# A change to a kernel

A Trainium2 kernel in raw Bass. Each change is traced through the code before it is run; then its result is given, and at the end why.

## The inputs

From the reference program:

~~~python
kernel_name = 'mk_decoder_preln_d1_seqx_r4_3f988f'
~~~

The reference program's inputs, by name, type and shape:

~~~text
x: float32 [4, 512, 512]
ctx_1024: float32 [4, 512, 256]
L0_attn_Wq: float32 [512, 512]
L0_attn_Wk: float32 [512, 512]
L0_attn_Wv: float32 [512, 512]
L0_attn_Wo: float32 [512, 512]
L0_xattn_Wq: float32 [128, 256]
L0_xattn_bq: float32 [128]
L0_xattn_Wk: float32 [128, 256]
L0_xattn_bk: float32 [128]
L0_ffn_gate_W_packed: int32 [4096, 256]
L0_ffn_gate_scales: float32 [4096, 16]
L0_ffn_up_W_packed: int32 [4096, 256]
L0_ffn_up_scales: float32 [4096, 16]
L0_ffn_down_W_packed: int32 [512, 2048]
L0_ffn_down_scales: float32 [512, 128]
~~~

## The kernel

This version passes the check below. Parts that the changes do not touch are left out, as marked.

~~~python
from contextlib import ExitStack
import numpy as np
import concourse.bass as bass
from concourse import mybir
F32 = mybir.dt.float32
F16 = mybir.dt.float16
I32 = mybir.dt.int32
U32 = mybir.dt.uint32
I16 = mybir.dt.int16
U8 = mybir.dt.uint8
ALU = mybir.AluOpType
ACT = mybir.ActivationFunctionType
AX = mybir.AxisListType
RMAX = bass.bass_isa.ReduceOp.max
P = 128
B, T, D = 4, 512, 512
HEADS, DH = 16, 32
C, DX = 256, 128
F = 4096
QBLOCK = 32
TT = T // P
KT = D // P
HG = HEADS // 4
UNITS = HG * TT
# ... lines 25 to 39 left out
        self.eng, self.sem, self.base, self.per, self.k = eng, sem, base, per, 0
# ... lines 41 to 47 left out
def decoder_layer(nc, x, ctx_1024, Wq, Wk, Wv, Wo, xWq, xbq, xWk, xbk, gate_p, gate_s, up_p, up_s, down_p, down_s, out):
    with ExitStack() as ctx:
        def sem(name):
            return ctx.enter_context(nc.semaphore(name))
# ... lines 52 to 57 left out
        qk_dram = nc.dram_tensor("qk_dram", (2, 2, D, T), F16, kind="Internal").ap()
        g_dram = nc.dram_tensor("g_dram", (P, 7, 2, 4, P), F16, kind="Internal").ap()
        wd_dram = nc.dram_tensor("wd_dram", (P, 2, 2, D), F16, kind="Internal").ap()
        xt_dram = nc.dram_tensor("xt_dram", (4, P, 2, 2, T), F16, kind="Internal").ap()
        xf_dram = nc.dram_tensor("xf_dram", (B, P, 2 * KT * T), F16, kind="Internal").ap()
        bank = [psum(f"bank{i}", [P, 512], F32) for i in range(8)]
# ... lines 64 to 70 left out
        def sb(name, shape, dt):
            return first.enter_context(nc.sbuf_tensor(name, shape, dt))
        w_split = sb("w_split", [P, 4, 2, KT, D], F16)
        prob = sb("prob", [P, 2, 4, T], F32)
        qk = sb("qk", [P, 4, 2, T], F16)
        xt = sb("xt", [P, 2, KT, T], F16)
        c_in = sb("c_in", [P, TT, C], F32)
        stack = sb("stack", [P, 2, HEADS, T], F16)
# ... lines 79 to 83 left out
        o_t = sb("o_t", [P, 2, HG, T], F16)
        att_t = sb("att_t", [P, 2, KT, T], F16)
# ... lines 86 to 89 left out
        pk_16 = sb("pk_16", [P, 6, C], F16)
# ... lines 91 to 94 left out
        r_col = sb("r_col", [P, 2, 4], F32)
        r_den = sb("r_den", [P, 2, P], F32)
        e_zero = sb("e_zero", [P, 2, 4], F32)
        v_zero = sb("v_zero", [P, 2, P], F32)
        ident = sb("ident", [P, P], F32)
        ident16 = sb("ident16", [P, P], F16)
# ... lines 101 to 103 left out
        t_in = [r.bitcast(F16).rearrange("p o (a t) -> p o a t", a=2) for r in (V[:], prob[:, 0])]
        t_pairs = [r.bitcast(F16).rearrange("p o (a t) -> p o a t", a=2) for r in (v_beyond[:, 0:2], prob_t[:, 1, 2:4])]
# ... lines 106 to 114 left out
        def split_pair(raw, ops, cols):
            return raw[:, 0:ops * cols * P].bitcast(F16).rearrange("p (o a c n) -> p o a c n", o=ops, a=2, c=cols)
        first_g = [(split_pair(t_a, 2, 3), split_pair(t_b, 1, 3), split_pair(prob_f32, 4, 3)),
                   (split_pair(t_a, 2, 1), split_pair(t_a[:, 2 * P:], 1, 1), split_pair(prob_f32, 4, 1))]
        first_wd = t_b.bitcast(F16).rearrange("p (a r d) -> p a r d", a=2, r=2)
# ... lines 120 to 145 left out
        G[0] = sb2("G0", [P, 7, 2, 4, P], F16)
        Wd[0] = sb2("Wd0", [P, 2, 2, D], F16)
        w_sum = sb2("w_sum", [P, 4, 3, P], F32)
        Wd[1] = sb2("Wd1", [P, 2, 2, D], F16)
        Wd[2] = sb2("Wd2", [P, 2, 2, D], F16)
        hid = sb2("hid", [P, 2, 2, 2, 2, T], F16)
# ... lines 152 to 157 left out
        xs[0] = sb2("xs0", [P, 7, 2, 2, T], F16)
        c11 = [sb2(f"c11_{x}", [P, T], F32) for x in range(2)]
        G[1] = sb2("G1", [P, 7, 2, 4, P], F16)
# ... lines 161 to 165 left out
        xs[1] = sb2("xs1", [P, 7, 2, 2, T], F16)
        G[2] = sb2("G2", [P, 7, 2, 4, P], F16)
# ... lines 168 to 175 left out
        st_full, st_out, st_scaled = (sem(n) for n in ("st_full", "st_out", "st_scaled"))
        sg_stored, su_stored, sd_stored = (sem(n) for n in ("sg_stored", "su_stored", "sd_stored"))
        xw_full, xw_done = sem("xw_full"), sem("xw_done")
        ln_step = [sem(f"ln{i}_step") for i in range(3)]
        ln_done = [sem(f"ln{i}_done") for i in range(3)]
        spread_full = [sem(f"spread{i}_full") for i in range(3)]
        spread_hi = [sem(f"spread{i}_hi") for i in range(3)]
        spread_lo = [sem(f"spread{i}_lo") for i in range(3)]
        qkv_full, qk_hi, qk_lo, v_out = (sem(n) for n in ("qkv_full", "qk_hi", "qk_lo", "v_out"))
        vb_full, vb_out, e_zero_done, v_zero_done = (sem(n) for n in ("vb_full", "vb_out", "e_zero_done", "v_zero_done"))
        stacked = [sem(f"stacked{i}") for i in range(4)]
        s_full, max_done, shift_done, exp_done = (sem(n) for n in ("s_full", "max_done", "shift_done", "exp_done"))
        qk_in, t_full = [sem(f"qk_in{i}") for i in range(4)], sem("t_full")
        pt_act, pt_dve, av_done, o_done, o_hi, o_lo = (sem(n) for n in ("pt_act", "pt_dve", "av_done", "o_done", "o_hi", "o_lo"))
        den_done, rcol_done, r_full, rden_out = (sem(n) for n in ("den_done", "rcol_done", "r_full", "rden_out"))
        wo_full, x1_done, mix_full, x2_done = (sem(n) for n in ("wo_full", "x1_done", "mix_full", "x2_done"))
        ct_full, ct_done, qkx_full, qkx_done = (sem(n) for n in ("ct_full", "ct_done", "qkx_full", "qkx_done"))
        en_full, en_max, en_exp, en_step, att_full, att_hi, att_lo = (
            sem(n) for n in ("en_full", "en_max", "en_exp", "en_step", "att_full", "att_hi", "att_lo"))
        pk_conv, pk_full, pk_out0, pk_out1, pk_stored = (sem(n) for n in ("pk_conv", "pk_full", "pk_out0", "pk_out1", "pk_stored"))
        xf_stored = sem("xf_stored")
        in_pk, in_xs = [sem("in_pk0"), sem("in_pk1")], [sem("in_xs0"), sem("in_xs1")]
        dq_step, dq_full, dq_sum, dq_hi = (sem(n) for n in ("dq_step", "dq_full", "dq_sum", "dq_hi"))
        ge_lo, uo_lo, wd_lo = sem("ge_lo"), sem("uo_lo"), sem("wd_lo")
        t_step, t_hi = [sem("t_step0"), sem("t_step1")], [sem("t_hi0"), sem("t_hi1")]
        sums_in, sums_step, sums_stored = [sem("sums_in0"), sem("sums_in1")], sem("sums_step"), sem("sums_stored")
        first_stored, first_in = sem("first_stored"), sem("first_in")
        prod, c_copied, comb, c22_out = (sem(n) for n in ("prod", "c_copied", "comb", "c22_out"))
        gel_out, int_out, hid_hi, hid_lo, down_done, acc_out = (
            sem(n) for n in ("gel_out", "int_out", "hid_hi", "hid_lo", "down_done", "acc_out"))
        out_stored, passed = sem("out_stored"), sem("passed")
        W_PARTS = 2 * KT + 2
        LN_PARTS = 2 * TT + 3 + 9 + TT
# ... lines 209 to 215 stand in the diff
            return sum(copied_by_act(v) for v in range(UNITS)) * n + sum(copied_by_act(v) for v in range(u + 1))
# ... lines 217 to 231 stand in the diff
                        return (pt_act, act_copies(n, u) - mine + j + 1) if j < mine else (pt_dve, vector_copies(n, u) - 3 + j)
            r, half = next((r, half) for r in range(HG) for half in range(2) if slot == pack_slot(r, half))
            return (pk_out0, pk_out1)[half], n * (NB // B) + r + 1
        AHEAD = 4
        CONTEXT_BANK = (6, 4, 5, 7)
        AT_RECIP, AT_DIVIDE = 9, 12
        AT_SUMS, AT_TURNED, AT_RECIPROCALS = 1, 3, 2
        AT_OUT = 0
        def beyond_units(n, u):
            return n * HG * (TT - 1) + u // TT * (TT - 1) + min(u % TT + 1, TT - 1)
        def alone(eng, sem, value):
            eng.wait_ge(sem, value)
            eng.sem_inc(passed, 1)
        def walk(body):
            def run(eng):
                for n in range(B):
                    body(n, n == B - 1)
            return run
        A11, A12, A22, S1, S2, S3, S4 = range(7)
        B11, B21, B22, T1, T2, T3, T4 = range(7)
        B12 = T4
        M1, M2, M3, M4, M5, M6, M7 = range(7)
# ... lines 254 to 257 left out
        BANK_Z, BANK_Y = 2, 3
# ... lines 259 to 261 left out
        XS_AT = (tuple(range(7)), (4, 5, 2, 3, 0, 1, 6))
# ... lines 263 to 275 left out
        def first_piece(half, which, a):
            cols = first_full.rearrange("p i (c r n) -> p i c r n", c=3, r=2)
            at = slice(0, 3) if half == 0 else slice(0, 1)
            if which == 3:
                return first_wd[:, a], first_full[:, :, 256:HALF]
            src = (cols[:, :, at, 0, :], cols[:, 1:2, at, 1, :], first_sum[:, :, at, :])[which]
            return first_g[half][which][:, :, a], src
        def piece(slot, half, which, a):
            if which == 3:
                return Wd[slot][:, a], w_full[:, :, 256:HALF]
            cols = w_full[:].rearrange("p i (c r n) -> p i c r n", c=3, r=2)
            at = slice(0, 3) if half == 0 else 3
            at_full = slice(0, 3) if half == 0 else 0
            if which == 0:
                return G[slot][:, A11:A22, a, at, :], cols[:, :, at_full, 0, :]
            if which == 1:
                return G[slot][:, A22, a, at, :], cols[:, 1, at_full, 1, :]
            return G[slot][:, S1:, a, at, :], w_sum[:, :, at_full, :]
# ... lines 294 to 337 left out
        def _(sp):
            sp.sem_inc(xf_stored, 16)
            sp.dma_start(X[:, 0:TT, :], x[0].rearrange("(t p) d -> p t d", p=P)).then_inc(ld_x0, 16)
            for i, src in enumerate((gate_s, up_s)):
                sp.dma_start(gs_in[:, i], src.rearrange("(p j) k -> p j k", p=P)).then_inc(ld_s, 16)
            sp.dma_start(ds_in[:], down_s.rearrange("(t p) k -> p t k", p=P)).then_inc(ld_s, 16)
            for w, src in enumerate((Wq, Wk, Wv, Wo)):
                sp.dma_start(w_raw[:, w], src.rearrange("(k p) n -> p k n", p=P)).then_inc(ld_w[w], 16)
            for i, (w, bv) in enumerate(((xWq, xbq), (xWk, xbk))):
# ... lines 347 to 355 left out
            def load_packed(nb):
                at = lambda rows: rows[nb] if isinstance(nb, int) else rows[bass.ds(nb, 1)]
                for i, src in enumerate((gate_p, up_p)):
                    rows = at(src.rearrange("(n p r) w -> n p r w", p=P, r=2))
                    rows = rows if isinstance(nb, int) else rows.rearrange("a p r w -> p (a r) w")
                    sp.dma_start(pk_in[:, 2 * i:2 * i + 2, :], rows).then_inc(ld_pk, 16)
                cols = at(down_p.rearrange("(t p) (n w) -> n p t w", p=P, w=P))
                cols = cols if isinstance(nb, int) else cols.rearrange("a p t w -> p (a t) w")
                sp.dma_start(pk_in[:, 4:6, :].rearrange("p a (b w) -> p (a b) w", w=P), cols).then_inc(ld_pk, 16)
            def store_sums(h):
                sp.wait_ge(sums_step, SUM_STEPS * h + SUM_STEPS)
                for i, src in enumerate((t_pairs[h][:, 0], t_pairs[h][:, 1], t_in[h][:, 0], t_in[h][:, 2])):
                    sp.dma_start(xt_dram[i][:, :, h, :], src).then_inc(sums_stored, 16)
            def stack_heads(n, groups, weights=None):
                def fetch(g):
                    c, which = g // 2, g % 2
                    sp.wait_ge(qk_in[g % 4], n * 32 + 16 * (g // 4) + 16)
                    for part in range(4):
                        hl = part % 2 if which == 0 else part // 2
                        sp.dma_start(stack[32 * part:32 * part + 32, which, 4 * c:4 * c + 4, :],
                                     qk_dram[which, hl, P * c:P * c + P, :].rearrange("(j d) t -> d j t", d=DH)).then_inc(stacked[g % 4], 16)
                for g in groups:
                    c, which = g // 2, g % 2
                    sp.wait_ge(qk_lo, n * 2 * HG + g + 1)
# ... lines 380 to 408 left out
            def load_half(hb, slot, ready):
                sp.dma_start(pk_in2[:, slot], packed_t[bass.ds(hb, 1)].rearrange("a p c -> p (a c)")).then_inc(in_pk[ready], 16)
                rows = scale_t[bass.ds(hb, 1)]
                sp.dma_start(sc_in[:, slot], bass.AP(rows.tensor, rows.offset, [[HALF, 8], [0, 16], [1, HALF]])).then_inc(in_pk[ready], 16)
# ... lines 413 to 417 left out
            def load_first_packed(half):
                sp.wait_ge(av_done, (half + 1) * UNITS)
                sp.dma_start(first_packed, packed_t[half]).then_inc(in_pk[half], 16)
            def store_first(half):
                sp.wait_ge((ge_lo, wd_lo)[half], 1)
                at = slice(0, 3) if half == 0 else slice(3, 4)
                for ops, src in zip((slice(A11, A22), slice(A22, S1), slice(S1, 7)), first_g[half]):
                    sp.dma_start(g_dram[:, ops, :, at, :], src).then_inc(first_stored, 16)
                if half == 1:
                    sp.dma_start(wd_dram, first_wd).then_inc(first_stored, 16)
            def load_first(hg):
                ops = slice(2 * hg, min(2 * hg + 2, 7))
                sp.dma_start(G[0][:, ops], g_dram[:, ops]).then_inc(first_in, 16)
                if hg == HG - 1:
# ... lines 432 to 437 left out
            def group_scored(hg):
                sp.wait_ge(s_full, (B - 1) * ROWS + (hg + 1) * ROWS // HG)
            def load_for_sums(h):
                for at, (b, nib) in enumerate(((1, 0), (0, 0), (1, 1), (0, 1))):
                    half = xf_dram[b].rearrange("p (a c i t) -> p a c i t", a=2, c=2, i=2)
                    sp.dma_start(t_in[h][:, at], half[:, :, h, nib, :]).then_inc(sums_in[h], 16)
# ... lines 444 to 447 left out
            def body(n, last):
                first_nb = n * (NB // B)
                if last:
                    sp.wait_ge(sd_stored, 16 * NB)
                    sp.wait_ge(v_out, B * TT)
# ... lines 453 to 489 left out
                if n == B - 2:
                    sp.wait_ge(xf_stored, 16 * 3)
                    sp.wait_ge(av_done, (n + 1) * UNITS)
# ... lines 493 to 495 left out
                if not last:
                    stack_heads(n + 1, range(2 * HG))
# ... lines 498 to 521 left out
        def _(pool):
# ... lines 523 to 527 left out
            nc.gpsimd.affine_select(out=ident[:], in_=ones[:, 0:P], compare_op=ALU.is_equal, fill=0.0, base=0,
                                    pattern=[[-1, P]], channel_multiplier=1).then_inc(const_done, 1)
            nc.gpsimd.affine_select(out=ident16[:], in_=ones[:, 0:P], compare_op=ALU.is_equal, fill=0.0, base=0,
# ... lines 531 to 535 left out
            def scaled(nb, half, nib):
# ... lines 537 to 543 left out
                ins = nc.gpsimd.tensor_tensor(full[:, nib], code[:, nib].bitcast(F16), scales, ALU.mult)
# ... lines 545 to 589 left out
            def convert(nb, r, a):
                if a == 0:
                    if r > 0:
                        pool.wait_ge(pk_full, 2 * nb)
                    alone(pool, ld_pk, (nb + 1) * 48)
                nc.gpsimd.tensor_copy(pk_16[:, a], pk_in[:, a].bitcast(U8).rearrange("p (c four) -> p c four", four=4)[:, :, 0]).then_inc(pk_conv, 1)
            def shift(n, u, j):
                pool.wait_ge(max_done, n * ROWS + 4 * u + j + 1)
                if u >= 2:
                    pool.wait_ge(exp_done, n * ROWS + 4 * (u - 2) + j + 1)
                    pool.wait_ge(e_zero_done, beyond_units(n, u - 2))
                nc.gpsimd.tensor_tensor(nmx[:, u % 2, j:j + 1], zero[:], mx[:, u % 2, j:j + 1], ALU.subtract).then_inc(shift_done, 1)
            def masked_values(n, u):
                hg, i = u // TT, u % TT
                if u >= 2:
                    pool.wait_ge(av_done, n * UNITS + u - 1)
# ... lines 606 to 608 left out
                nc.gpsimd.tensor_tensor(v_zero[:, u % 2].rearrange("p (j d) -> p j d", j=4),
                                        v_beyond[:, i, P * hg:P * hg + P].rearrange("p (j d) -> p j d", j=4),
                                        e_zero[:, u % 2, :].unsqueeze(2).to_broadcast([P, 4, DH]), ALU.mult).then_inc(v_zero_done, 1)
            def out_tail(n, hg):
                pool.wait_ge(o_hi, n * HG + hg + 1)
                nc.gpsimd.tensor_tensor(o_t[:, 1, hg, :], o_sum[:], o_t[:, 0, hg, :], ALU.subtract).then_inc(o_lo, 1)
            def sum_part(h, step):
                x = lambda at, a: t_in[h][:, at, a]
# ... lines 617 to 619 left out
                if step == 0:
                    pool.wait_ge(av_done, (B - 1) * UNITS)
# ... lines 622 to 645 left out
                for which in pieces(1):
                    tail(1, 1, which)
                corner(1, 0)
                corner(1, 1)
                for step in range(6):
                    operand_part(pool, nc.gpsimd, 1, step)
                pool.wait_ge(t_step[0], 6)
                for step in range(6, T_STEPS):
                    operand_part(pool, nc.gpsimd, 1, step)
            def body(n, last):
                for u in range(UNITS):
                    r, i = u // TT, u % TT
                    for j in range(4):
                        shift(n, u, j)
                        if j == 1 and u > 0 and i > 0:
                            masked_values(n, u - 1)
                        if j > 0 and i > 1:
                            convert(n * (NB // B) + r, r, 3 * i + j - 7)
                        if j == 3 and i == 2 and r > 0:
                            out_tail(n, r - 1)
                if n < B - 2:
                    first_weights(n)
                if n == B - 2:
                    for h in range(2):
                        for step in range(SUM_STEPS):
                            if (h, step) == (0, 7):
                                pool.wait_ge(ln_done[1], (n + 1) * TT)
                            sum_part(h, step)
                if last:
                    closing()
            walk(body)(pool)
            def gate_up(m, early, late):
                if early is not None:
                    weight_sums(*early)
# ... lines 680 to 696 left out
        def _(pe):
# ... lines 698 to 701 left out
            def spread(st, n, banks):
                for k in range(KT):
                    for t in range(TT):
# ... lines 705 to 708 left out
                        mm = pe.transpose(bank[banks + k][:, P * t:P * t + P], src, ident[:])
                    mm.then_inc(spread_full[st], 1)
            def qkv(n, groups):
                for g in groups:
                    bk = bank[g % 4 if g < 11 else 6]
# ... lines 714 to 722 left out
                    for k in range(KT):
                        if opening and g < 2:
                            pe.wait_ge(w_lo, KT * g + k + 1)
                        if g < 8:
                            w, c = g % 2, g // 2
                            mm = three(bk[:], lambda a: w_split[:, w, a, k, P * c:P * c + P], lambda a: xt[:, a, k, :], k == 0, k == KT - 1)
                        else:
                            t = 11 - g
                            mm = three(bk[:], lambda a: xt[:, a, k, P * t:P * t + P], lambda a: w_split[:, 2, a, k, :], k == 0, k == KT - 1)
                    mm.then_inc(qkv_full, 1)
            def scores(n, u, j):
# ... lines 734 to 737 left out
                if u > 0:
                    pe.wait_ge(exp_done, n * ROWS + 4 * (u - 1) + j + 1)
                elif j == 2:
                    pe.wait_ge(v_out, n * TT + 3)
# ... lines 742 to 746 left out
            def turn(n, u, j):
                i, slot = u % TT, turn_slot(4 * u + j)
                pe.wait_ge(exp_done, n * ROWS + 4 * u + j + 1)
                if slot < 3:
                    pe.wait_ge(att_lo, n * KT + (2, 3, 4)[slot])
                if slot >= 3:
                    pe.wait_ge(*turn_read(n, slot - 3))
                for k in range(wide[i] // P):
                    mm = pe.transpose(turn_bank(slot)[:, P * k:P * k + P], prob[:, u % 2, j, P * k:P * k + P], ident[:])
                mm.then_inc(t_full, 1)
            def values(n, u):
# ... lines 758 to 767 stand in the diff
                    pe.wait_ge(v_zero_done, beyond_units(n, u))
                for k in range(blocks + (i < TT - 1)):
                    for j in range(4):
                        h = 4 * hg + j
                        lhs, rhs = (V[:, k, DH * h:DH * h + DH], prob_t[:, u % 2, j, P * k:P * k + P]) if k < blocks else \
                                   (v_zero[:, u % 2, DH * j:DH * j + DH], ident[:])
# ... lines 774 to 784 stand in the diff
                pe.wait_ge(pk_out0, (n + 1) * (NB // B))
                pe.wait_ge(pk_out1, (n + 1) * (NB // B))
                for t in range(TT):
                    for k in range(KT):
                        mm = three(bank[4 + t][:], lambda a: o_t[:, a, k, P * t:P * t + P], lambda a: w_split[:, 3, a, k, :], k == 0, k == KT - 1)
                    mm.then_inc(wo_full, 1)
            def mix(n):
                pe.wait_ge(spread_lo[1], n * KT + KT)
                pe.wait_ge(att_lo, n * KT + KT)
                for t in range(TT):
                    for k in range(KT):
                        mm = three(bank[4 + t][:], lambda a: o_t[:, a, k, P * t:P * t + P], lambda a: att_t[:, a, k, :], k == 0, k == KT - 1)
                    mm.then_inc(mix_full, 1)
            def context_in(n):
                pe.wait_ge(ld_ctx, n * 16 + 16)
                for cc in range(2):
                    for t in range(TT):
                        mm = pe.transpose(bank[4 + cc][:, P * t:P * t + P], c_in[:, t, P * cc:P * cc + P], ident[:])
                    mm.then_inc(ct_full, 1)
            def context_qk(n):
                pe.wait_ge(ct_done, n * 2 + 2)
                for i in range(2):
                    for cc in range(2):
                        mm = pe.matmul(bank[6 + i][:], xw_t[:, cc, i, :], c_t[:, cc, :], start=(cc == 0), stop=(cc == 1))
                    mm.then_inc(qkx_full, 1)
            def value_sum(n, m):
                pe.wait_ge(v_out, n * TT + m + 1)
                if m == 0:
                    pe.wait_ge(qk_lo, n * 8 + 8)
                else:
                    pe.wait_ge(vb_out, n * (TT - 1) + m)
                pe.matmul(bank[3][:], mask[:, 0:P], V[:, TT - 1 - m, :], start=True, stop=True).then_inc(vb_full, 1)
            def energies(n):
                pe.wait_ge(qkx_done, n * 2 + 2)
                for m in range(TT):
                    pe.matmul(bank[4 + m][:], qk_x[:, 0, P * m:P * m + P], qk_x[:, 1, :], start=True, stop=True).then_inc(en_full, 1)
            def context_out(n, pieces):
                pe.wait_ge(en_step, n * 5 + 5)
                for k in pieces:
# ... lines 824 to 841 stand in the diff
                if (x, which) == (0, M2):
                    pe.wait_ge(ge_lo, nb + 1)
                    if again:
                        pe.wait_ge(gel_out, 4 * m)
                elif (x, which) == (1, M2):
                    pe.wait_ge(uo_lo, nb + 1)
                    if again:
                        pe.wait_ge(int_out, 4 * m - 1)
                elif which == M5 and (x == 1 or again):
                    pe.wait_ge(comb, 4 * m + 2 if x == 1 else 4 * m)
                elif which == M3 and (x == 1 or again):
# ... lines 853 to 861 left out
                if isinstance(m, int) and m in (0, 2) and x == 0:
                    if which == M2 and m == 0:
                        pe.wait_ge(in_xs[0], 16 * 7)
                        pe.wait_ge(first_in, 16 * (HG + 1))
# ... lines 866 to 872 left out
                at = x if which in (M2, M1, M4, M7) else BANK_Z if which == M3 else BANK_Y
                onto = which in (M1, M4, M7, M6)
                for h in range(2):
                    mm = three(bank[at][:], lambda a: G[slot][:, op_w, a, 2 * x + h, :], lambda a: xs[pair][:, XS_AT[pair][op_x], a, h, :],
                               h == 0 and not onto, h == 1, onto)
                mm.then_inc(prod, 1)
            def products(m, part, pair, slot, nb):
                for x, which in ORDER[part]:
                    product(m, x, which, pair, slot, nb)
            def down(w, pair, beta, slots, nbs):
# ... lines 883 to 895 left out
                for t in range(TT):
                    for r in range(2):
                        mm = three(bank[4 + t][:], lambda a: hid[:, beta, 1, r, a, P * t:P * t + P], lambda a: Wd[slots[1]][:, a, r, :], False, r == 1)
                    mm.then_inc(down_done, 1)
# ... lines 900 to 908 left out
            def turn_scales(groups):
                for g in groups:
                    if g >= 4:
                        pe.wait_ge(st_out, g - 3)
                    for e in range(4):
                        o = bank[4 + g % 4][0:16, P * e:P * e + P] if g < 16 else bank[4][:, P * e:P * e + P]
                        mm = pe.transpose(o, gs_in[:, g // 8, 8 * (g % 8 // 2) + 2 * e + g % 2, :] if g < 16 else ds_in[:, e, :], ident[:])
                    mm.then_inc(st_full, 1)
            def turn_context_weights():
                pe.wait_ge(ld_small, 64)
                pe.wait_ge(st_out, 17)
                for cc in range(2):
                    for i in range(2):
                        mm = pe.transpose(bank[5][:, 256 * cc + P * i:256 * cc + P * i + P], xw[:, i, P * cc:P * cc + P], ident[:])
                mm.then_inc(xw_full, 1)
# ... lines 924 to 976 left out
                    scores(n + 1, 0, AHEAD - 1)
                    qkv(n + 1, (11,))
            pe.wait_ge(const_done, 3)
            pe.wait_ge(ld_s, 48)
            turn_scales(range(6))
            pe.wait_ge(ln_done[0], TT)
            spread(0, 0, 0)
            turn_scales(range(6, 17))
            between(-1, False, True)
            def body(n, last):
                for u in range(UNITS):
# ... lines 988 to 1006 stand in the diff
            walk(body)(pe)
            over_groups(group)(pe)
        @block.scalar
        def _(act):
            def spread_heads(st, n, banks):
                for k in range(KT):
                    act.wait_ge(spread_full[st], n * KT + k + 1)
                    nc.scalar.activation(spread_to(st, n, 0, k), bank[banks + k][:], ACT.Copy, scale=XF if st == 2 else XS).then_inc(spread_hi[st], 1)
            def qkv_heads(n, groups):
                for g in groups:
                    act.wait_ge(qkv_full, n * 12 + g + 1)
# ... lines 1018 to 1023 left out
                    else:
# ... lines 1025 to 1028 left out
                        nc.scalar.copy(V[:, 11 - g, :], bank[g % 4 if g < 11 else 6][:]).then_inc(v_out, 1)
            def exp(n, u, j):
                i = u % TT
                act.wait_ge(shift_done, n * ROWS + 4 * u + j + 1)
                if u >= 2:
                    act.wait_ge(t_full, n * ROWS + 4 * (u - 2) + j + 1)
                nc.scalar.activation(prob[:, u % 2, j, 0:wide[i]], bank[j][:, 0:wide[i]], ACT.Exp,
                                     bias=nmx[:, u % 2, j:j + 1], accum_out=den[:, u % 2, j:j + 1]).then_inc(exp_done, 1)
            def exp_zero(n, u):
                if u >= 2:
                    act.wait_ge(den_done, beyond_units(n, u - 2))
                    act.wait_ge(v_zero_done, beyond_units(n, u - 2))
                act.wait_ge(shift_done, n * ROWS + 4 * u + 4)
                nc.scalar.activation(e_zero[:, u % 2, :], nmx[:, u % 2, :], ACT.Exp).then_inc(e_zero_done, 1)
            def turned(n, u, j):
                i = u % TT
                act.wait_ge(t_full, n * ROWS + 4 * u + j + 1)
                if u >= 2:
                    act.wait_ge(av_done, n * UNITS + u - 1)
                nc.scalar.copy(prob_t[:, u % 2, j, 0:wide[i]], turn_bank(turn_slot(4 * u + j))[:, 0:wide[i]]).then_inc(pt_act, 1)
            def recip_out(n, u):
# ... lines 1050 to 1056 stand in the diff
                    act.wait_ge(xf_stored, n * 16 + 16)
                nc.scalar.copy(o_t[:, 0, hg, :], o_sum[:]).then_inc(o_hi, 1)
            def repacked(n, r):
                nb = n * (NB // B) + r
                act.wait_ge(pk_full, 2 * nb + 1)
                act.wait_ge(sd_stored, 16 * NB)
                if r > 0:
                    act.wait_ge(pk_stored, 32 * nb)
                nc.scalar.copy(pk_t[:, 0], turn_bank(pack_slot(r, 0))[:].bitcast(F16)[:, 0:HALF]).then_inc(pk_out0, 1)
            def context_in(n):
                for cc in range(2):
                    act.wait_ge(ct_full, n * 2 + cc + 1)
                    nc.scalar.copy(c_t[:, cc, :], bank[4 + cc][:]).then_inc(ct_done, 1)
# ... lines 1070 to 1080 left out
            def value_sum_out(n):
                act.wait_ge(vb_full, n * (TT - 1) + 1)
                nc.scalar.copy(v_beyond[:, TT - 2, :], bank[3][:]).then_inc(vb_out, 1)
            def context_heads(n, pieces):
                for k in pieces:
                    act.wait_ge(att_full, n * KT + k + 1)
                    nc.scalar.copy(att_t[:, 0, k, :], bank[CONTEXT_BANK[k]][:]).then_inc(att_hi, 1)
            def heads(nb, half, slot, after=None):
                if after is not None:
                    act.wait_ge(prod, after)
                for which in pieces(half):
                    weights_whole(act, nb, half, which)
                    dst, src = piece(slot, half, which, 0)
                    nc.scalar.copy(dst, src).then_inc(dq_hi, 1)
            def operand_head(h, i):
                act.wait_ge(t_step[h], T_HI[i])
                nc.scalar.copy(xs[1][:, XS_AT[1][(T1, T2, T3, T4)[i]], 0, h, :], t_sum[:, h, (0, 1, 0, 1)[i]]).then_inc(t_hi[h], 1)
            def copy(m, x, which):
                act.wait_ge(prod, product_done(m, x, which))
                if not isinstance(m, int) or m > 0:
                    if which == M5:
                        act.wait_ge(c22_out, 2 * m - 1 + x)
                    else:
                        act.wait_ge((int_out, hid_lo)[x], 4 * m - 3 + {M2: 0, M1: 3, M4: 1}[which])
                dst = {M2: c11, M1: c12, M4: c22, M5: m5}[which][x]
                nc.scalar.copy(dst[:], bank[BANK_Y if which == M5 else x][:]).then_inc(c_copied, 1)
# ... lines 1107 to 1119 left out
            def hidden_head(m, w, q, idx):
# ... lines 1121 to 1124 left out
                nc.scalar.copy(hid[:, beta, q, r, 0, :], quarter(1, idx)[:]).then_inc(hid_hi, 1)
            def gate_up_head(m, w, q, weights):
                copy(m, 0, M2)
                copy(m, 0, M5)
                copy(m, 1, M2)
                copy(m, 0, M1)
                gelu(m, 0)
                copy(m, 1, M1)
                gelu(m, 3)
                copy(m, 0, M4)
                if weights is not None:
                    heads(*weights)
                copy(m, 1, M5)
                hidden_head(m, w, q, 0)
                copy(m, 1, M4)
# ... lines 1140 to 1145 left out
            def between(n, prev, nxt):
                if nxt and not prev:
                    qkv_heads(0, (0, 1))
                    act.wait_ge(xw_full, 1)
                    nc.scalar.copy(xw_t[:].rearrange("p a b c -> p (a b c)"), bank[5][:]).then_inc(xw_done, 1)
# ... lines 1151 to 1164 left out
                else:
                    gate_up_head(0, 0, 0, None)
                    act.wait_ge(av_done, B * UNITS)
# ... lines 1168 to 1210 left out
            def turned_scales(groups):
                for g in groups:
# ... lines 1213 to 1218 left out
                    nc.scalar.copy(dst, src).then_inc(st_out, 1)
# ... lines 1220 to 1226 left out
            for w in range(2):
                for k in range(KT):
                    split_head(w, slice(k, k + 1))
            turned_scales(range(13, 17))
            between(-1, False, True)
            def body(n, last):
                for u in range(UNITS):
                    for j in range(4):
                        if u == 1 and j == 0:
                            act.wait_ge(att_full, n * KT + KT)
                        if u > 0:
                            exp(n, u, j)
                        if j == 3 and u % TT < TT - 1:
                            exp_zero(n, u)
                        if j == AT_OUT and u % TT == 2 and u > TT:
                            out_head(n, u // TT - 1)
                        if j >= 2:
                            turned(n, u, j - 2)
                        elif j == 0 and u > 0:
                            if copied_by_act(u - 1) > 2:
                                turned(n, u - 1, 2)
                        if j == 3 and u % TT == 0 and u > 0:
                            repacked(n, u // TT - 1)
                        h = 4 * u + j - AT_RECIP
                        if h >= 0 and h % 4 == 0:
                            recip_out(n, h // 4)
                turned(n, UNITS - 1, 2)
                if not last:
                    spread_heads(0, n + 1, 0)
                for u in range((ROWS - 1 - AT_RECIP) // 4 + 1, UNITS - 1):
                    recip_out(n, u)
                repacked(n, HG - 1)
                recip_out(n, UNITS - 1)
                out_head(n, HG - 1)
                between(n, True, not last)
            walk(body)(act)
            def group(g, res):
                for pair in range(2):
                    if res == 0 and pair == 0:
                        continue
# ... lines 1267 to 1283 left out
        def _(dve):
# ... lines 1285 to 1328 left out
            def row_max(n, u, j):
                i = u % TT
                if u >= 2:
                    dve.wait_ge(shift_done, n * ROWS + 4 * (u - 2) + j + 1)
                alone(dve, s_full, n * ROWS + 4 * u + j + 1)
# ... lines 1334 to 1337 left out
            def turned(n, u, j):
                i = u % TT
                dve.wait_ge(t_full, n * ROWS + 4 * u + j + 1)
                if u >= 2:
                    dve.wait_ge(av_done, n * UNITS + u - 1)
                nc.vector.tensor_copy(prob_t[:, u % 2, j, 0:wide[i]], turn_bank(turn_slot(4 * u + j))[:, 0:wide[i]]).then_inc(pt_dve, 1)
            def all_tokens(n, u):
                i = u % TT
                if i < TT - 1:
                    dve.wait_ge(exp_done, n * ROWS + 4 * u + 4)
                    dve.wait_ge(e_zero_done, beyond_units(n, u))
                    nc.vector.scalar_tensor_tensor(den_all[:, u % 2, :], e_zero[:, u % 2, :], float(T - wide[i]), den[:, u % 2, :],
                                                   ALU.mult, ALU.add).then_inc(den_done, 1)
            def reciprocals(n, u):
                if u % TT < TT - 1:
                    dve.wait_ge(den_done, beyond_units(n, u))
                    sums = den_all
                else:
                    dve.wait_ge(exp_done, n * ROWS + 4 * u + 4)
                    sums = den
                nc.vector.reciprocal(r_col[:, u % 2, :], sums[:, u % 2, :]).then_inc(rcol_done, 1)
            def divide(n, u):
                hg, i = u // TT, u % TT
                if i == 0 and hg > 0:
                    dve.wait_ge(o_hi, n * HG + hg)
                    dve.wait_ge(o_lo, n * HG + hg)
                dve.wait_ge(rden_out, n * UNITS + u + 1)
                dve.wait_ge(av_done, n * UNITS + u + 1)
                nc.vector.scalar_tensor_tensor(o_sum[:, P * i:P * i + P], bank[6][:, P * (u % 2):P * (u % 2) + P], QS, r_den[:, u % 2, :],
                                               ALU.mult, ALU.mult).then_inc(o_done, 1)
            def out_tail(n, hg):
                dve.wait_ge(o_hi, n * HG + hg + 1)
                nc.vector.tensor_tensor(o_t[:, 1, hg, :], o_sum[:], o_t[:, 0, hg, :], ALU.subtract).then_inc(o_lo, 1)
            def repacked(n, r):
                nb = n * (NB // B) + r
                dve.wait_ge(pk_full, 2 * nb + 2)
                dve.wait_ge(sd_stored, 16 * NB)
                if r > 0:
                    dve.wait_ge(pk_stored, 32 * nb)
                nc.vector.tensor_copy(pk_t[:, 1], turn_bank(pack_slot(r, 1))[:].bitcast(F16)[:, 0:HALF]).then_inc(pk_out1, 1)
            def residual(n, full, banks, factor, done):
                for t in range(TT):
                    dve.wait_ge(full, n * TT + t + 1)
                    at = n * TT + t
                    xv = X[:, at, :] if isinstance(at, int) else X[:, bass.ds(at, 1), :].rearrange("p a d -> p (a d)")
# ... lines 1383 to 1422 left out
            def scaled(nb, half):
# ... lines 1424 to 1427 left out
                nc.vector.tensor_tensor(w_full[:], codes[:].rearrange("p a c -> p (a c)").bitcast(F16).rearrange("p (a c) -> p a c", a=2),
                                        sc_in[:, half].unsqueeze(1).to_broadcast([P, 2, HALF]), ALU.mult).then_inc(dq_full, 1)
            def tails(nb, half, slot):
                for which in pieces(half):
                    dve.wait_ge(dq_hi, 7 * nb + 3 * half + which + 1)
                    (lo, full), hi = piece(slot, half, which, 1), piece(slot, half, which, 0)[0]
# ... lines 1434 to 1437 left out
            def corner(m, x, idx):
                at, which, first = (BANK_Z, M3, M2) if idx == 0 else (BANK_Y, M6, M1)
# ... lines 1440 to 1442 left out
                nc.vector.tensor_tensor(dst[:], bank[at][:], dst[:], ALU.add).then_inc(comb, 1)
# ... lines 1444 to 1605 left out
            def opening_tails():
# ... lines 1607 to 1611 left out
                for i, scales in enumerate((gs_in[:, 0].rearrange("p n k -> p (n k)"), gs_in[:, 1].rearrange("p n k -> p (n k)"),
# ... lines 1613 to 1632 left out
            dve.wait_ge(ld_x1, 16)
            def body(n, last):
                for u in range(UNITS):
                    for j in range(4):
                        if u > 0:
                            row_max(n, u, j)
                        if j == AT_SUMS and u > 0:
                            all_tokens(n, u - 1)
                        if j == AT_TURNED - 1 and u > 0 and copied_by_act(u - 1) == 2:
                            turned(n, u - 1, 2)
                        if j == AT_TURNED and u > 0:
                            turned(n, u - 1, 3)
                        if j == AT_RECIPROCALS and u > 0:
                            reciprocals(n, u - 1)
# ... lines 1647 to 1653 stand in the diff
                divide(n, UNITS - 3)
                if last:
                    unpack(1, 0, range(3))
                reciprocals(n, UNITS - 1)
                turned(n, UNITS - 1, 3)
                if not last:
                    spread_tails(0, n + 1, 0)
                divide(n, UNITS - 2)
                repacked(n, HG - 1)
                divide(n, UNITS - 1)
                out_tail(n, HG - 1)
                between(n, True, not last)
                if not last:
                    dve.wait_ge(ld_x, 16 * (B - 2))
            walk(body)(dve)
# ... lines 1669 to 1697 left out
def kernel(**inputs):
# ... lines 1699 to 1708 left out
    for i, (shape, dtype) in enumerate(_OUTS):
# ... lines 1710 to 1715 left out
~~~

## The check

Each version is built for the chip and then run in the instruction-level simulator with its race detector on. The run must end, and the outputs must be finite and agree with the reference within bounds. A version can fail by a data race, a semaphore race, a deadlock, NaN or inf, wrong values, a read of memory that it has not written, or a refusal by the build. The simulator fills memory that was never written with NaN and refuses most reads of bytes that still belong to an earlier tile.

## Change 1, to the kernel above

~~~diff
--- before.py
+++ after.py
@@ -209,7 +209,9 @@
         ROWS = 4 * UNITS
         wide = [(i + 1) * P for i in range(TT)]
         def turn_slot(h):
-            return h + 2 * (max(0, h - 2) // 16) + max(0, h // 4 - 1)
+            first_halves = sum(h > 16 * (r + 1) + 1 for r in range(HG - 1))
+            second_halves = sum(h > 16 * (r + 1) + 3 for r in range(HG - 1))
+            return h + first_halves + second_halves
         def copied_by_act(u):
             return 2 if u % TT == TT - 1 and u < UNITS - 1 else 3
         def act_copies(n, u):
@@ -217,15 +219,11 @@
         def vector_copies(n, u):
             return 4 * (n * UNITS + u + 1) - act_copies(n, u)
         def pack_slot(r, half):
-            return (turn_slot(16 * r + 17) + 1 if r < HG - 1 else recip_slot(UNITS - 2) + 1) + half
-        def recip_slot(u):
-            return turn_slot(4 * u + 7) + 1 if u < UNITS - 1 else pack_slot(HG - 1, 1) + 1
+            return turn_slot(16 * (r + 1) + 1 + 2 * half) + 1 if r < HG - 1 else turn_slot(ROWS - 1) + 1 + half
         def turn_bank(slot):
             return bank[(4, 5, 7)[slot % 3]]
         def turn_read(n, slot):
             for u in range(UNITS):
-                if slot == recip_slot(u):
-                    return rden_out, n * UNITS + u + 1
                 for j in range(4):
                     if slot == turn_slot(4 * u + j):
                         mine = copied_by_act(u)
@@ -758,10 +756,8 @@
                 hg, i = u // TT, u % TT
                 pe.wait_ge(pt_act, act_copies(n, u))
                 pe.wait_ge(pt_dve, vector_copies(n, u))
-                if u == 0:
-                    pe.wait_ge(v_out, n * TT + TT)
-                if u >= 1:
-                    pe.wait_ge(o_done, n * UNITS + u)
+                if u >= 2:
+                    pe.wait_ge(o_done, n * UNITS + u - 1)
                 blocks = wide[i] // P
                 at = P * (u % 2)
                 if i < TT - 1:
@@ -774,11 +770,14 @@
                         mm = pe.matmul(bank[6][32 * j:32 * j + 32, at:at + P], lhs, rhs, start=(k == 0), stop=(k == blocks - (i == TT - 1)))
                 mm.then_inc(av_done, 1)
             def recips(n, u):
-                slot = recip_slot(u)
-                pe.wait_ge(*turn_read(n, slot - 3))
+                if u == 0:
+                    pe.wait_ge(v_out, n * TT + TT)
+                if u >= 2:
+                    pe.wait_ge(rden_out, n * UNITS + u - 1)
                 pe.wait_ge(rcol_done, n * UNITS + u + 1)
+                at = P * (2 + u % 2)
                 for j in range(4):
-                    mm = pe.matmul(turn_bank(slot)[32 * j:32 * j + 32, 0:P], r_col[:, u % 2, j:j + 1].to_broadcast([P, DH]), ident[:], start=True, stop=True)
+                    mm = pe.matmul(bank[6][32 * j:32 * j + 32, at:at + P], r_col[:, u % 2, j:j + 1].to_broadcast([P, DH]), ident[:], start=True, stop=True)
                 mm.then_inc(r_full, 1)
             def out_proj(n):
                 pe.wait_ge(o_lo, n * HG + HG)
@@ -824,18 +823,17 @@
                     for m in range(TT):
                         mm = pe.transpose(bank[CONTEXT_BANK[k]][:, P * m:P * m + P], e_p[:, m, P * k:P * k + P], ident[:])
                     mm.then_inc(att_full, 1)
-            def repack(n, r):
+            def repack(n, r, half):
                 nb = n * (NB // B) + r
                 pe.wait_ge(pk_conv, 6 * nb + 6)
-                for half in range(2):
-                    pe.wait_ge(*turn_read(n, pack_slot(r, half) - 3))
-                    bk = turn_bank(pack_slot(r, half))[:].bitcast(F16)
-                    tiles = [[(0, 0), (1, 0)], [(0, 1), (1, 1)], [(2, 0), (3, 0)]] if half == 0 else \
-                            [[(2, 1), (3, 1)], [(4, 0), (4, 1)], [(5, 0), (5, 1)]]
-                    for q in range(3):
-                        for e, (a, w) in enumerate(tiles[q]):
-                            mm = pe.transpose(bk[:, 256 * q + P * e:256 * q + P * e + P], pk_16[:, a, P * w:P * w + P], ident16[:])
-                    mm.then_inc(pk_full, 1)
+                pe.wait_ge(*turn_read(n, pack_slot(r, half) - 3))
+                bk = turn_bank(pack_slot(r, half))[:].bitcast(F16)
+                tiles = [[(0, 0), (1, 0)], [(0, 1), (1, 1)], [(2, 0), (3, 0)]] if half == 0 else \
+                        [[(2, 1), (3, 1)], [(4, 0), (4, 1)], [(5, 0), (5, 1)]]
+                for q in range(3):
+                    for e, (a, w) in enumerate(tiles[q]):
+                        mm = pe.transpose(bk[:, 256 * q + P * e:256 * q + P * e + P], pk_16[:, a, P * w:P * w + P], ident16[:])
+                mm.then_inc(pk_full, 1)
             def product(m, x, which, pair, slot, nb):
                 op_w, op_x = PRODUCTS[which]
                 again = not isinstance(m, int) or m > 0
@@ -988,19 +986,21 @@
                     for j in range(4):
                         if u + 1 < UNITS:
                             scores(n, u + 1, j)
+                        ahead_of_turn = u % TT == TT - 1
+                        if j == 1 and u > 0 and ahead_of_turn:
+                            recips(n, u - 1)
+                            values(n, u - 1)
                         turn(n, u, j)
                         if j == 3 and u == UNITS - 1 and not last:
                             pe.wait_ge(ln_done[0], (n + 2) * TT)
                             spread(0, n + 1, 0)
-                        if j == 1 and u == UNITS - 1:
+                        if j in (1, 3) and u % TT == 0 and u > 0:
+                            repack(n, u // TT - 1, j // 2)
+                        if j == 1 and u > 0 and not ahead_of_turn:
+                            recips(n, u - 1)
                             values(n, u - 1)
-                        if j == 3 and u > 0:
-                            recips(n, u - 1)
-                            if u < UNITS - 1:
-                                values(n, u - 1)
-                        if j == 1 and u % TT == 0 and u > 0:
-                            repack(n, u // TT - 1)
-                repack(n, HG - 1)
+                repack(n, HG - 1, 0)
+                repack(n, HG - 1, 1)
                 recips(n, UNITS - 1)
                 values(n, UNITS - 1)
                 between(n, True, not last)
@@ -1050,7 +1050,7 @@
                 act.wait_ge(r_full, n * UNITS + u + 1)
                 if u >= 2:
                     act.wait_ge(o_done, n * UNITS + u - 1)
-                nc.scalar.copy(r_den[:, u % 2, :], turn_bank(recip_slot(u))[:, 0:P]).then_inc(rden_out, 1)
+                nc.scalar.copy(r_den[:, u % 2, :], bank[6][:, P * (2 + u % 2):P * (3 + u % 2)]).then_inc(rden_out, 1)
             def out_head(n, hg):
                 act.wait_ge(o_done, n * UNITS + 4 * hg + 4)
                 if hg == 0:
@@ -1647,7 +1647,7 @@
                         h = 4 * u + j - AT_DIVIDE
                         if h >= 0 and h % 4 == 0:
                             divide(n, h // 4)
-                        if j == 0 and u % TT == 1 and u > TT:
+                        if j == 2 and u % TT == 1 and u > TT:
                             repacked(n, u // TT - 1)
                         if not last and j == 1 and u in (4, 6, 8, 10):
                             norm_part(0, n + 1, LN_PARTS - TT + u // 2 - 2)
~~~

### Trace

1. The diff, hunk by hunk.
 - `turn_slot`: numbering of turn slots over banks (4, 5, 7); gaps now only for the two packed halves.
 - `pack_slot`, `recip_slot`, `turn_read`: reciprocals lose their slots; the halves sit after turns 16(r+1)+1 and 16(r+1)+3.
 - `values`: the `v_out` wait moves out; the `o_done` wait goes from `n * UNITS + u` (u >= 1) to `n * UNITS + u - 1` (u >= 2).
 - `recips`: writes `bank[6]` columns 256 to 511 by parity, in place of a turn bank; new waits on `v_out` and `rden_out`.
 - `repack`: one half per call.
 - PE `body`: new places for `recips`, `values` and `repack`.
 - ACT `recip_out`: reads `bank[6]` at `P * (2 + u % 2)`.
 - DVE `body`: `repacked` moves from j == 0 to j == 2.

2. Slot numbering, by hand. `turn_slot(17)` = 17, since h > 17 is false. `pack_slot(0, 0)` = 18. `turn_slot(18)` = 19 and `turn_slot(19)` = 20. `pack_slot(0, 1)` = `turn_slot(19) + 1` = 21, and `turn_slot(20)` = 22. At the end `turn_slot(63)` = 63 + 3 + 3 = 69, so the last halves take 70 and 71. No slot is used twice and none is skipped, so `turn_read(slot - 3)` always finds an owner.

3. Can the packed halves deadlock? PE calls `repack(n, 0, 0)` at u = 4, j = 1, after turn 17. It waits on slot 15, which is turn (3, 3). That is the last DVE copy of u = 3, made at DVE u = 4, j = 3. The DVE gets there through `row_max(4, 3)`, whose scores PE issued at its u = 3. Half 1, slot 21, waits on slot 18, giving `pk_out0` >= 4n + 1. ACT reaches `repacked` at u = 4, j = 3, needing only `pk_full` from half 0 and `sd_stored`. Turn (5, 2), slot 24, waits on slot 21, giving `pk_out1`, which the DVE raises at its u = 5, j = 2. Before that the DVE needs scores of u = 5, issued in PE's u = 4. The chain has no cycle.

4. Can the reordered `recips` and `values` deadlock? At u = 3, `ahead_of_turn` holds, so `recips(2)` and `values(2)` come before turn (3, 1). They need `rcol_done` for 2, from `reciprocals` at DVE u = 3, j = 2, and turned (2, 3) at j = 3. The DVE's `row_max(3, 0..3)` needs scores of u = 3, all issued in PE's u = 2. `values(2)` needs `o_done` >= 1, from `divide(0)` at DVE u = 3, j = 0, whose `rden_out` 1 comes from `recip_out(0)` at ACT u = 2, j = 1. At the end `recips(15)` needs `rden_out` 14, given by `recip_out(13)` at ACT u = 15, j = 1, and `values(15)` needs `divide(13)`, the DVE's first call after its loop. No cycle shows in the printed order.

5. Operands and overwrites at byte level. `recips(u)` writes columns 256 + 128(u % 2), up to 511 at most, so the 2 KiB bank is not left. The parity column of u is reused only after `rden_out` >= u - 1, which means `recip_out(u - 2)` is done. The `values` column is reused after `o_done` >= u - 1, meaning `divide(u - 2)` is done. `r_col` by parity: `reciprocals(u)` follows `divide(u - 2)` on the DVE, which waited on `rden_out` of u - 2, hence on `recips(u - 2)`. Addresses do not overlap.

6. Do the `start` flags damage a neighbouring group? `recips` uses `start=True`, which clears bits over the whole bank in each quadrant. It runs between complete `values` groups, never inside one, and clearing touches bits, not data. Results from `values(u - 1)` stay readable. Moving `v_out` into `recips(0)` keeps it ahead of the first new write of bank 6, since `recips(0)` precedes `values(0)` on the PE. This is sound.

7. The question that step 5 leaves open is the bank itself. The Trainium skill's PSUM page says two different engines may not access one bank in the same 32-partition quadrant at once, even at disjoint columns, and that two reads count too. `recips` and `values` each write `bank[6][32 * j:32 * j + 32, ...]` for j = 0 to 3, so every quadrant is touched; `recip_out` and `divide` read all 128 partitions.

8. First pair: PE `values(u)` against ACT `recip_out(u)`. On the PE the order is `recips(n, u - 1)` then `values(n, u - 1)`. Take u - 1 = 0. The last `recips(0)` matmul raises `r_full` to 1, and ACT may run `nc.scalar.copy(r_den[:, u % 2, :], bank[6][:, P * (2 + u % 2):P * (3 + u % 2)])`. Meanwhile `values(0)` waits only on `pt_act`, `pt_dve` and, for i < 3, `v_zero_done`. None of these comes after `rden_out` 1: ACT's `recip_out(0)` is at h = 0, which is u = 2, j = 1, while `values(0)` needs only the copies of unit 0. Nothing orders this read with writes of the next PE groups either. `values(1)` at PE u = 2, j = 1 has no `o_done` wait (u >= 2 is required) and no `rden_out` wait, so it writes bank 6 unordered with `recip_out(0)`.

9. Second pair: PE `values(u)` against DVE `divide(u - 1)`. For u = 5 the wait is `o_done` >= 16n + 4, which covers `divide(3)`. `divide(4)` reads `bank[6][:, 0:128]` after `av_done` 5 and `rden_out` 5, and `values(5)` writes columns 128 to 255 of the same bank. The old wait `o_done` >= n * UNITS + u covered `divide(4)`; that cover is gone. `recips(5)` likewise has no `o_done` wait.

10. Third pair: DVE `divide(u - 1)` against ACT `recip_out(u)`, both reading bank 6. `recip_out(u)` waits on `o_done` >= u - 1, i.e. `divide(u - 2)`, and `divide(u - 1)` waits on `rden_out` >= u. So read against read is unordered too. In the earlier form the reciprocals lay in turn banks, so this pair did not meet in bank 6.

11. Weighing. Numbering, waits for liveness, addresses and bits hold in steps 2 to 6. The fault is the missing order between PE, ACT and DVE on bank 6, present from unit 0 or 1 of every pass. Values would stay right by address, so no wrong number is expected ahead of it. The forecast is a data race, as a PSUM bank conflict on bank 6, met first between `recip_out` and the following `values`, or between `divide` and the next `values`.

Verdict before the run: it fails with a data race (chance of passing: 8 in 100).

### Result

The version failed with a data race.

~~~text
PsumBankConflict: PSUM bank conflict (core 0): PE WRITE(bank6) and the earlier Activation READ(bank6) both use PSUM bank 6, partitions 0-31, and nothing orders them: the earlier instruction is Activation instruction #81 and engine PE is only synchronized with Activation instructions through #80.
Prior Instruction I-11259 : ACT TensorCopy wait:S[r_full]>=1 out=[dt.float32@r_den_set:[[256, 128], [1, 128]]] in=[dt.float32@bank6_set+256:[[512, 128], [1, 128]]]  update:S[rden_out]++1
Current Instruction I-2924 :  PE Matmult wait:S[rcol_done]>=2 out=[dt.float32@bank6_set+384:[[512, 32], [1, 128]]] in=[dt.float32@ident_set:[[128, 128], [1, 128]], dt.float32@r_col_set+4:[[8, 128], [0, 32]]] start_tensor_calc=True stop_tensor_calc=True tile_size=(128, 32) tile_position=(0, 0) 
~~~

## Trying a fix

Steps 7 to 10 found this fault. The write at `bank6_set+384` with `rcol_done` >= 2 is `recips(0, 1)`; the Activation read at +256 is `recip_out(0, 0)`. A repair needs `recips` after the last divide and `recip_out` after `values`, which orders all three engines.

~~~diff
--- before.py
+++ after.py
@@ -773,6 +773,6 @@
                 if u == 0:
                     pe.wait_ge(v_out, n * TT + TT)
-                if u >= 2:
-                    pe.wait_ge(rden_out, n * UNITS + u - 1)
+                if u >= 1:
+                    pe.wait_ge(o_done, n * UNITS + u)
                 pe.wait_ge(rcol_done, n * UNITS + u + 1)
                 at = P * (2 + u % 2)
@@ -1049,4 +1049,5 @@
             def recip_out(n, u):
                 act.wait_ge(r_full, n * UNITS + u + 1)
+                act.wait_ge(av_done, n * UNITS + u + 1)
                 if u >= 2:
                     act.wait_ge(o_done, n * UNITS + u - 1)
~~~

Bank 6 now runs `recips(u)`, `values(u)`, `recip_out(u)`, `divide(u)`, `recips(u + 1)`, each link a wait or PE order. The new risk is deadlock: `recips(u - 1)` at PE (u, 1) needs `divide(u - 2)` at DVE (u + 1, 0), whose scores PE issued at (u, 0) and whose `recip_out` is at ACT (u, 1). The tail also unwinds. A fault hidden in left-out lines remains possible, but a pass is likely. Chance of passing: 86 in 100.

The patched version passed the check.

The run confirms that the two waits together clear the check, with no deadlock; neither was run alone, nor the version on a chip. They cure the fault and give up PE's overlap with the preceding divide. The new `av_done` wait adds needed order only at u = 15; earlier, ACT's `turned(u + 1, 2)` already supplies it, or `turned(u + 1, 1)` at u = 2, 6 and 10, where the DVE makes the copy `(u + 1, 2)` and PE runs `values(u)` before turn (u + 1, 1). It makes the `r_full` wait redundant, as `recips` makes that in `values`. The pair named in the message is in step 8's remark on "the next PE groups".

## Why change 1 failed

The deciding rule is the bank and quadrant rule on the Trainium skill's PSUM page: a collision raises an error and mostly corrupts the read. A chip is exposed whenever the two overlap; not run. The wait on `rden_out`, two units back, protects bytes, not the bank. Before the change, reciprocals lay in turn banks guarded by `turn_read`, and `values` waited for `o_done` >= `n * UNITS + u`.

The trace in hindsight. The forecast was right. Step 7 decided it, with step 8's remark that the read is unordered with "writes of the next PE groups".

Step 8 is false in its first pair: "while `values(0)` needs only the copies of unit 0", as if `recip_out(0)` could overlap it. ACT runs `turned(1, 2)` at u = 2, j = 0, before `recip_out(0)`; it needs `t_full` >= 7, which PE raises after `values(0)`. That pair is ordered; only at u = 15 does `recip_out` face its own `values` unordered.

Step 11's "between `recip_out` and the following `values`" is false as the pair met first: the message shows `recips(1)`, which precedes `values(1)`.

Step 9 holds on recount and was not reported. Step 10's "So read against read is unordered too" is false up to u = 13: ACT runs `exp(u + 2, 1)` just before `recip_out(u)`, and that `exp` needs `shift_done`, hence `max_done`, for `row_max(u + 2, 1)`, which the DVE runs after `divide(u - 1)` at its u + 2, j = 0. Only at u = 14 and 15, where `recip_out(u)` comes after ACT's loop, is that pair unordered. The patched version orders both pairs. Step 3's `4n + 1` takes `NB // B` as 4, which is not printed.

To carry over. When results are moved into a PSUM bank that other engines already use, check every read and write of that bank across engines by bank and quadrant, not by column. A wait for the same-parity buffer two units back does not by itself order the neighbouring unit's read.
